# A change to a kernel

A Trainium2 kernel in raw Bass. Each change is traced through the code before it is run; then its result is given, and at the end why.

## The inputs

From the reference program:

~~~python
kernel_name = 'mk_adaln_attn_ffn_d1_seqx_r8_3b5f33'
~~~

The reference program's inputs, by name, type and shape:

~~~text
x: float32 [32, 128, 128]
cond_512: float32 [32, 64]
L0_cond_weight: float32 [128, 128]
L0_cond_bias: float32 [128]
L0_cond_affine_w: float32 [128, 64]
L0_cond_affine_b: float32 [128]
L0_attn_Wq: float32 [128, 1024]
L0_attn_Wk: float32 [128, 256]
L0_attn_Wv: float32 [128, 256]
L0_attn_Wpost: float32 [1024, 128]
L0_cond2_k_aff_w: float32 [128, 64]
L0_cond2_k_aff_b: float32 [128]
L0_cond2_k_w: float32 [128, 128]
L0_cond2_k_b: float32 [128]
L0_cond2_o_aff_w: float32 [128, 64]
L0_cond2_o_aff_b: float32 [128]
L0_cond2_o_w: float32 [128, 128]
L0_cond2_o_b: float32 [128]
L0_ffn_gate_w: float32 [8, 128]
L0_ffn_W1: float32 [8, 128, 128]
L0_ffn_b1: float32 [8, 128]
L0_ffn_W2: float32 [8, 128, 128]
L0_ffn_b2: float32 [8, 128]
~~~

## The kernel

This version passes the check below. Parts that the changes do not touch are left out, as marked.

~~~python
from contextlib import ExitStack
import numpy as np
import concourse.bass as bass
from concourse import mybir
F32 = mybir.dt.float32
BF16 = mybir.dt.bfloat16
I32 = mybir.dt.int32
ALU = mybir.AluOpType
ACT = mybir.ActivationFunctionType
AX = mybir.AxisListType
P = 128
BATCH = 32
TOKENS = BATCH * P
COND = 64
GROUPS, HPG, KEY = 4, 4, 64
HEADS = GROUPS * HPG
CHUNKS = HEADS * KEY // P
MH, MD = 16, 8
SHIFTS = MH // 2 + 1
EXPERTS = 8
CAP = int(1.25 * TOKENS / EXPERTS)
QUAD = 4
QUADS = BATCH // QUAD
CLAMP = 256.0
EPS = 1e-8
KEY_SCALE = 1.0 / KEY ** 0.5
MIX_SCALE = 1.0 / MD ** 0.5
LOOP_FROM, LOOP_TO = 4, BATCH - 2
def build(nc, xT, condT, aff_wT, aff_b, mod_wT, mod_b, wq, wk, wv, wpost, gate_wT,
          w1, b1T, w2, b2, out):
    ctx = ExitStack()
    with ctx:
        def sb(name, shape, dt=F32):
            return ctx.enter_context(nc.sbuf_tensor(name, shape, dt))
        def pb(name, shape, dt=F32):
            return ctx.enter_context(nc.psum_tensor(name, shape, dt))
        def sem(name):
            return ctx.enter_context(nc.semaphore(name))
        x_all = sb("x_all", [P, TOKENS])
        tok_all = sb("tok_all", [P, TOKENS])
        acc_all = sb("acc_all", [P, BATCH, P])
# ... lines 42 to 58 left out
        b2_rows = sb("b2_rows", [P, P // EXPERTS, P])
# ... lines 60 to 85 left out
        pair = sb("pair", [P, SHIFTS, P])
        score = sb("score", [P, MH, 2 * MH])
        h_max = sb("h_max", [P, MH])
        shifted = sb("shifted", [P, MH, MH])
        weight = sb("weight", [P, 2, MH, MH])
        h_den = sb("h_den", [P, MH])
        h_rden = sb("h_rden", [P, MH])
        mix_lo = sb("mix_lo", [P, MH // 2, P])
        mix_hi = sb("mix_hi", [P, MH // 2, P])
        mix_sum = sb("mix_sum", [P, P])
        mix = sb("mix", [P, P])
# ... lines 97 to 116 left out
        gatesT = sb("gatesT", [P, 2, P])
        w1_now = sb("w1_now", [P, P])
        b1_now = sb("b1_now", [P, 1])
        hT = sb("hT", [P, 2, QUAD * P])
        w2_run = sb("w2_run", [P, EXPERTS, P])
        gate_run = sb("gate_run", [P, EXPERTS, BATCH])
        bank_s = pb("bank_s", [P, HPG, P])
        bank_t = [pb(f"bank_t{i}", [P, HPG, P]) for i in range(2)]
        bank_a = [pb(f"bank_a{i}", [P, 512]) for i in range(2)]
        misc = [pb(f"misc{i}", [P, QUAD, P]) for i in range(3)]
        bank_e = [bank_s, misc[2]]
        bank_b = [bank_a[0], bank_a[1]]
        def att_bank(g):
            return bank_a[g % 2][:, 0:HPG * (KEY + 1)].rearrange("p (w e) -> p w e", e=KEY + 1)
        s_ld_mod, s_ld_modw, s_ld_x0, s_ld_x, s_ld_qkv = (sem("ld_mod"), sem("ld_modw"), sem("ld_x0"),
                                                         sem("ld_x"), sem("ld_qkv"))
        s_ld_post, s_ld_ffn = sem("ld_post"), sem("ld_ffn")
        s_out = sem("out_written")
        s_const, s_blank, s_zero = sem("const"), sem("blank"), sem("zero")
        s_style_mm, s_style, s_sq, s_power_mm = sem("style_mm"), sem("style"), sem("sq"), sem("power_mm")
        s_power, s_root, s_demod = sem("power"), sem("root"), sem("demod")
        s_xs, s_y_mm, s_y_raw, s_yT, s_xy = sem("xs"), sem("y_mm"), sem("y_raw"), sem("yT"), sem("xy")
        s_q_mm, s_q, s_kv_mm, s_k, s_v = sem("q_mm"), sem("q"), sem("kv_mm"), sem("k"), sem("v")
# ... lines 140 to 143 left out
        s_attT_mm, s_attT = sem("attT_mm"), sem("attT")
        s_post_mm, s_x1T, s_x1s, s_kx_mm, s_kxT = sem("post_mm"), sem("x1T"), sem("x1s"), sem("kx_mm"), sem("kxT")
        s_kxn_mm, s_kx2, s_x1n_mm, s_x1n = sem("kxn_mm"), sem("kx2"), sem("x1n_mm"), sem("x1n")
        s_pair, s_score, s_twice, s_mirror = sem("pair"), sem("score"), sem("twice"), sem("mirror")
        s_hmax, s_shifted, s_weight = sem("hmax"), sem("shifted"), sem("weight")
        s_hden, s_hrden, s_lo, s_hi = sem("hden"), sem("hrden"), sem("lo"), sem("hi")
        s_msum, s_mix, s_mixT_mm, s_mixT = sem("msum"), sem("mix"), sem("mixT_mm"), sem("mixT")
        s_o_mm, s_tok, s_tok_kept, s_log_mm, s_log = (sem("o_mm"), sem("tok"), sem("tok_kept"),
                                                      sem("log_mm"), sem("log"))
        s_rt, s_rt_exp, s_cnt_mm, s_gT_mm, s_gT = sem("rt"), sem("rt_exp"), sem("cnt_mm"), sem("gT_mm"), sem("gT")
        s_b2_mm, s_b2_copy, s_b2 = sem("b2_mm"), sem("b2_copy"), sem("b2")
        s_gate_now, s_w2_now, s_b1 = sem("gate_now"), sem("w2_now"), sem("b1")
        s_w1, s_h_mm, s_h, s_e_mm = sem("w1"), sem("h_mm"), sem("h"), sem("e_mm")
        s_e = sem("e")
        ROUTE_STEPS = {}
        def n(b):
            return b + 1
        def need(eng, s, v):
            if not (isinstance(v, int) and v <= 0):
                eng.wait_ge(s, v)
        def has(b):
            return not isinstance(b, int) or 0 <= b < BATCH
        def bank_users(bank, s):
            a, c, h, d = s + 1, s - 1, s - 2, s - 3
            return ((("q0", a, [(s_q, 2 * a + 1)]), ("q1", a, [(s_q, 2 * a + 2)]),
                     ("kv", a, [(s_v, n(a)), (s_k, 4 * n(a))]), ("y", a + 1, [(s_y_raw, n(a + 1))])),
                    (("att0", c, [(s_attT, 2 * c + 1)]), ("neg", s, [(s_neg, n(s))]), ("kx", c, [(s_kxT, n(c))]),
                     ("kxn", c, [(s_kx2, n(c))]), ("o", d, [(s_tok, n(d))])),
                    (("att1", c, [(s_attT, 2 * c + 2)]), ("post", c, [(s_x1T, n(c))]), ("mix", d, [(s_mixT, n(d))]),
                     ("x1n", c, [(s_x1n, n(c))]), ("log", d, [(s_log, n(d))])))[bank]
        def bank_free(eng, bank, s, use):
            now = bank_users(bank, s)
            at = [u[0] for u in now].index(use)
            for _, b, readers in (*reversed(now[:at]), *reversed(bank_users(bank, s - 1))):
                if has(b):
                    for sm, v in readers:
                        eng.wait_ge(sm, v)
                    return
        def slots(eng, slot):
            for s in range(-2, LOOP_FROM):
                slot(s, s % 2)
            with eng.Fori(LOOP_FROM // 2, LOOP_TO // 2) as two:
                slot(two * 2, 0)
                slot(two * 2 + 1, 1)
            for s in range(LOOP_TO, BATCH + 3):
                slot(s, s % 2)
        def col(b):
            return bass.ds(b * P, P)
        block = ctx.enter_context(nc.Block())
        @block.vector
        def _(dve):
            V = nc.vector
            V.memset(ones[:, :], 1.0).then_inc(s_zero, 1)
            V.memset(b2_rows[:, :, :], 0.0).then_inc(s_zero, 1)
            V.memset(k_pad[:, :, :, :, :], 0.0).then_inc(s_zero, 1)
            V.memset(v1[:, :, :, :], 1.0).then_inc(s_zero, 1)
            V.memset(row_max[:, :], 0.0).then_inc(s_zero, 1)
            dve.wait_ge(s_ld_modw, 16)
            V.tensor_tensor(modw_sq[:, :, :], modw_sb[:, :, :], modw_sb[:, :, :], ALU.mult).then_inc(s_sq, 1)
            dve.wait_ge(s_style, 3)
            V.tensor_tensor(style_sq[:, :, :], style[:, :, :], style[:, :, :], ALU.mult).then_inc(s_sq, 1)
            dve.wait_ge(s_power_mm, 1)
            V.tensor_scalar(power[:, :, :], misc[1][:, 0, 0:3 * BATCH].rearrange("p (m b) -> p m b", m=3),
                            EPS, None, ALU.add).then_inc(s_power, 1)
            dve.wait_ge(s_root, 1)
            V.reciprocal(inv_root[:, :, :], root[:, :, :]).then_inc(s_demod, 1)
            dve.wait_ge(s_demod, 1)
            V.tensor_tensor(newton[:, :, :], inv_root[:, :, :], inv_root[:, :, :], ALU.mult).then_inc(s_demod, 1)
            dve.wait_ge(s_demod, 2)
            V.tensor_tensor(newton[:, :, :], newton[:, :, :], power[:, :, :], ALU.mult).then_inc(s_demod, 1)
            dve.wait_ge(s_demod, 3)
            V.tensor_scalar(newton[:, :, :], newton[:, :, :], -0.5, 1.5, ALU.mult, ALU.add).then_inc(s_demod, 1)
            dve.wait_ge(s_demod, 4)
            V.tensor_tensor(demod[:, :, :], newton[:, :, :], inv_root[:, :, :], ALU.mult).then_inc(s_demod, 1)
            dve.wait_ge(s_zero, 5)
            def group_max(s, g):
                dve.wait_ge(s_s_mm, 4 * s + g + 1)
                need(dve, s_neg_mm, n(s - 1))
                V.tensor_reduce(row_max[:, HPG * g:HPG * (g + 1)], bank_s[:, :, :], AX.X,
                                ALU.max).then_inc(s_max, 1)
            def invert(s, g):
                dve.wait_ge(s_av_mm, 4 * s + g + 1)
                need(dve, s_att, 4 * s + g - 1)
                V.reciprocal(recip_den[:, g % 2, :].unsqueeze(2), att_bank(g)[:, :, KEY:KEY + 1]).then_inc(s_rden, 1)
            def normalise(s, g):
                need(dve, s_attT_mm, 2 * n(s - 1))
                dve.wait_ge(s_rden, 4 * s + g + 1)
                V.tensor_tensor(att[:, HPG * g:HPG * (g + 1), :], att_bank(g)[:, :, 0:KEY],
                                recip_den[:, g % 2, :].unsqueeze(2).to_broadcast([P, HPG, KEY]),
                                ALU.mult).then_inc(s_att, 1)
            def slot(s, j):
                a, c, h, d = s + 1, s - 1, s - 2, s - 3
                A, B, C, H, D = has(a), has(s), has(c), has(h), has(d)
# ... lines 237 to 239 left out
                if A:
                    dve.wait_ge(s_yT, n(a))
                    V.tensor_tensor(x_all[:, col(a)], x_all[:, col(a)], yT[:, :], ALU.add).then_inc(s_xy, 1)
                if D:
                    dve.wait_ge(s_weight, n(d))
                    need(dve, s_mix, n(d - 1))
                    V.tensor_tensor(mix_lo[:, :, :].rearrange("p r (h e) -> p r h e", e=MD),
                                    weight[:, jd, 0:MH // 2, :].unsqueeze(3).to_broadcast([P, MH // 2, MH, MD]),
                                    bass.AP(kx2, jd * 2 * P, [[4 * P, P], [MD, MH // 2], [MD, MH], [1, MD]]),
                                    ALU.mult).then_inc(s_lo, 1)
                if D:
                    V.tensor_reduce(h_den[:, :], weight[:, jd, :, :].rearrange("p r h -> p h r"), AX.X,
                                    ALU.add).then_inc(s_hden, 1)
                    dve.wait_ge(s_lo, 4 * d + 1)
                    V.tensor_tensor(mix_lo[:, 0:4, :], mix_lo[:, 0:4, :], mix_lo[:, 4:8, :], ALU.add).then_inc(s_lo, 1)
                if C:
                    dve.wait_ge(s_post_mm, n(c))
                    dve.wait_ge(s_xy, n(c))
                    need(dve, s_x1n_mm, n(c - 1))
                    need(dve, s_x1s, n(c - 1))
                    V.tensor_tensor(x1T[:, :], misc[2][:, 0, :], x_all[:, col(c)], ALU.add).then_inc(s_x1T, 1)
                if D:
                    dve.wait_ge(s_hden, n(d))
                    V.reciprocal(h_rden[:, :], h_den[:, :]).then_inc(s_hrden, 1)
                    dve.wait_ge(s_lo, 4 * d + 2)
                    V.tensor_tensor(mix_lo[:, 0:2, :], mix_lo[:, 0:2, :], mix_lo[:, 2:4, :], ALU.add).then_inc(s_lo, 1)
                    dve.wait_ge(s_lo, 4 * d + 3)
                    V.tensor_tensor(mix_lo[:, 0, :], mix_lo[:, 0, :], mix_lo[:, 1, :], ALU.add).then_inc(s_lo, 1)
                if D:
                    dve.wait_ge(s_lo, 4 * d + 4)
                    dve.wait_ge(s_hi, 4 * d + 4)
                    V.tensor_tensor(mix_sum[:, :], mix_lo[:, 0, :], mix_hi[:, 0, :], ALU.add).then_inc(s_msum, 1)
                    dve.wait_ge(s_hrden, n(d))
                    dve.wait_ge(s_msum, n(d))
                    need(dve, s_mixT_mm, n(d - 1))
                    V.tensor_tensor(mix[:, :].rearrange("p (h e) -> p h e", e=MD),
                                    mix_sum[:, :].rearrange("p (h e) -> p h e", e=MD),
                                    h_rden[:, :].unsqueeze(2).to_broadcast([P, MH, MD]), ALU.mult).then_inc(s_mix, 1)
                if H:
                    dve.wait_ge(s_pair, n(h))
                    need(dve, s_shifted, n(h - 1))
                    V.tensor_reduce(score[:, 0:SHIFTS, 0:MH], pair[:, :, :].rearrange("p r (h e) -> p r h e", e=MD),
                                    AX.X, ALU.add).then_inc(s_score, 1)
                if H:
                    dve.wait_ge(s_score, n(h))
                    V.tensor_copy(score[:, 1:MH // 2, MH:2 * MH], score[:, 1:MH // 2, 0:MH]).then_inc(s_twice, 1)
                if H:
                    dve.wait_ge(s_twice, n(h))
                    top = MH // 2 - 1
                    V.tensor_copy(score[:, SHIFTS:MH, 0:MH],
                                  bass.AP(score, top * (2 * MH - 1) + MH,
                                          [[2 * MH * MH, P], [-(2 * MH - 1), top], [1, MH]])).then_inc(s_mirror, 1)
                if H:
                    dve.wait_ge(s_mirror, n(h))
                    V.tensor_reduce(h_max[:, :], score[:, :, 0:MH].rearrange("p r h -> p h r"), AX.X,
                                    ALU.max).then_inc(s_hmax, 1)
                if H:
                    dve.wait_ge(s_hmax, n(h))
                    need(dve, s_weight, n(h - 1))
                    V.tensor_tensor(shifted[:, :, :], score[:, :, 0:MH],
                                    h_max[:, :].unsqueeze(1).to_broadcast([P, MH, MH]),
                                    ALU.subtract).then_inc(s_shifted, 1)
                if A:
                    dve.wait_ge(s_k, 4 * n(a))
                    need(dve, s_s_mm, 4 * n(a - 2))
                    V.tensor_copy(k16[:, ja, :, :, :], k_pad[:, ja, :, :, :]).then_inc(s_k16, 1)
                if B:
                    invert(s, 0)
                if B:
                    normalise(s, 0)
                if B:
# ... lines 311 to 323 left out
                if has(a + 1):
                    dve.wait_ge(s_y_raw, n(a + 1))
                    need(dve, s_kv_mm, n(a))
                    need(dve, s_xy, n(a))
                    V.tensor_scalar(yT[:, :], y_raw[:, :], CLAMP, -CLAMP, ALU.min, ALU.max).then_inc(s_yT, 1)
                if B:
                    invert(s, 3)
# ... lines 331 to 334 left out
            def step(ins):
                steps[0] += 1
                ins.then_inc(s_rt, 1)
                dve.wait_ge(s_rt, steps[0])
                return steps[0]
            def over_e(t):
                return t[:, :].unsqueeze(2).to_broadcast([P, BATCH, EXPERTS])
            def over_t(t):
                return t[:, :].unsqueeze(1).to_broadcast([P, BATCH, EXPERTS])
            def first_largest(src, dst):
                step(V.tensor_reduce(r_max[:, :], src[:, :, :], AX.X, ALU.max))
                step(V.tensor_tensor(cand[:, :, :], src[:, :, :], over_e(r_max), ALU.is_equal))
                step(V.tensor_tensor(cand[:, :, :], cand[:, :, :], over_t(rank8), ALU.mult))
                step(V.tensor_reduce(r_key[:, :], cand[:, :, :], AX.X, ALU.max))
                step(V.tensor_tensor(dst[:, :, :], over_t(rank8), over_e(r_key), ALU.is_equal))
# ... lines 350 to 377 left out
            step(V.tensor_tensor(t88[:, :, :], index8[:, :].unsqueeze(2).to_broadcast(wide),
                                 place[:, :].unsqueeze(1).to_broadcast(wide), ALU.is_equal))
            step(V.tensor_tensor(t88[:, :, :], t88[:, :, :], index8[:, :].unsqueeze(1).to_broadcast(wide), ALU.mult))
            step(V.tensor_reduce(order_f[:, :], t88[:, :, :], AX.X, ALU.add))
            ROUTE_STEPS["order"] = step(V.tensor_copy(order[:, :], order_f[:, :]))
            step(V.tensor_reduce(kept[:, :], keep[:, :], AX.X, ALU.add))
            step(V.tensor_scalar(n_run[:, 0:1], kept[:, :], 2.0, None, ALU.max))
            ROUTE_STEPS["n"] = step(V.tensor_scalar(n_run[:, 1:2], kept[:, :], -1.0, 1.0, ALU.add, ALU.max))
            V.memset(r_key[:, :], 0.0).then_inc(s_e, 2 * QUAD)
            runs = dve.value_load(n_run[0:1, 0:1], min_val=2, max_val=EXPERTS - 1)
            dve.wait_ge(s_b2, QUADS)
            with dve.Fori(0, runs) as k:
                with dve.Fori(0, QUADS // 2) as two:
                    q = two * 2
                    for i in range(2):
                        dve.wait_ge(s_gate_now, k + 1)
                        dve.wait_ge(s_e_mm, k * QUADS + q + i + 1)
                        for t in range(QUAD):
                            tile = (q + i) * QUAD + t
                            row = acc_all[:, bass.ds(tile, 1), :].rearrange("p a f -> p (a f)")
                            gate = gate_run[:, :, :].rearrange("p k t -> p (k t)")[:, bass.ds(k * BATCH + tile, 1)]
                            V.scalar_tensor_tensor(out=row, in0=bank_e[i][:, t, :], scalar=gate, in1=row,
                                                   op0=ALU.mult, op1=ALU.add).then_inc(s_e, 1)
        @block.sync
        def _(sp):
# ... lines 403 to 406 left out
            half = TOKENS // 2
            sp.dma_start(x_all[:, 0:QUAD * P], xT[:, 0:QUAD * P]).then_inc(s_ld_x0, 16)
            sp.dma_start(wk_sb[:, :], wk).then_inc(s_ld_qkv, 16)
            sp.dma_start(wv_sb[:, :], wv).then_inc(s_ld_qkv, 16)
            sp.dma_start(wq_sb[:, :], wq).then_inc(s_ld_qkv, 16)
            sp.dma_start(x_all[:, QUAD * P:half], xT[:, QUAD * P:half]).then_inc(s_ld_x, 16)
            sp.dma_start(x_all[:, half:TOKENS], xT[:, half:TOKENS]).then_inc(s_ld_x, 16)
            sp.dma_start(wpost_sb[:, :, :], wpost.rearrange("(c k) n -> k c n", k=P)).then_inc(s_ld_post, 16)
            sp.dma_start(gate_sb[:, :], gate_wT).then_inc(s_ld_post, 16)
# ... lines 416 to 419 left out
            for i in range(P // EXPERTS):
                sp.dma_start(b2_rows[i * EXPERTS:(i + 1) * EXPERTS, i, :], b2).then_inc(s_ld_ffn, 16)
            sp.wait_ge(s_rt, ROUTE_STEPS["n"])
            before_last = sp.value_load(n_run[0:1, 1:2], min_val=1, max_val=EXPERTS - 1)
            for q in range(QUADS):
                sp.wait_ge(s_e, before_last * (QUADS * QUAD) + (q + 3) * QUAD)
                sp.dma_start(out[q * QUAD * P:(q + 1) * QUAD * P, :].rearrange("(t p) c -> p t c", p=P),
                             acc_all[:, q * QUAD:(q + 1) * QUAD, :]).then_inc(s_out, 16)
            sp.wait_ge(s_out, 16 * QUADS)
        @block.tensor
        def _(pe):
# ... lines 431 to 444 left out
            def scores(s, j, g):
                need(pe, s_max, 4 * s + g)
                for i in range(2):
                    last = mm(bank_s[:, 2 * i:2 * i + 2, :], q16[:, j, 2 * g + i, :],
                              k16[:, j, g, :, :], start=(i == 0), stop=True, skip_group_check=True)
                last.then_inc(s_s_mm, 1)
            def scores_t(s, j, g):
                need(pe, s_prob, 4 * s + g - 1)
                for par in range(2):
                    mm(bank_t[g % 2][:, par:HPG:2, :], k_pad[:, j, g, par, :],
                       qT[:, j, 2 * g:2 * g + 2, :], start=(par == 0), stop=False, skip_group_check=True)
                for w in range(HPG):
                    last = mm(bank_t[g % 2][:, w, :], pick[:, HPG * g + w, :], neg_max[:, :],
                              start=False, stop=True, skip_group_check=True)
                last.then_inc(s_t_mm, 1)
            def attend(s, j, g):
                pe.wait_ge(s_prob, 4 * s + g + 1)
                need(pe, s_att, 4 * s + g - 1)
                for w in range(HPG):
                    last = mm(att_bank(g)[:, w, :], prob[:, g % 2, w, :], v1[:, j, g, :],
                              start=(w == 0), stop=True, skip_group_check=True)
                last.then_inc(s_av_mm, 1)
            def queries(b, half):
                for c in range(4 * half, 4 * half + 4):
                    last = mm(misc[0][:, c % 4, :], wq_sb[:, c * P:(c + 1) * P], yT[:, :],
                              start=(c % 4 == 0), stop=True, skip_group_check=True)
                last.then_inc(s_q_mm, 1)
            def att_transpose(b, half):
                pe.wait_ge(s_att, 4 * b + 2 * half + 2)
                for c in range(4 * half, 4 * half + 4):
                    last = nc.tensor.transpose(misc[1 + half][:, c % 4, :],
                                               att[:, 2 * c:2 * c + 2, :].rearrange("p h e -> p (h e)"),
                                               ident[:, :])
                last.then_inc(s_attT_mm, 1)
            def slot(s, j):
                a, c, h, d = s + 1, s - 1, s - 2, s - 3
                A, B, C, H, D = has(a), has(s), has(c), has(h), has(d)
# ... lines 482 to 511 left out
                if C:
                    bank_free(pe, 1, s, "kx")
                    pe.wait_ge(s_x1s, n(c))
                    mm(misc[1][:, 0, :], modw_sb[:, 1, :], x1s[:, :], start=True, stop=True).then_inc(s_kx_mm, 1)
                if B:
                    scores_t(s, j, 1)
# ... lines 518 to 520 left out
                if D:
                    bank_free(pe, 2, s, "mix")
                    pe.wait_ge(s_mix, n(d))
                    nc.tensor.transpose(misc[2][:, 0, :], mix[:, :], ident[:, :]).then_inc(s_mixT_mm, 1)
                if A:
                    bank_free(pe, 0, s, "kv")
# ... lines 527 to 536 left out
                if D:
                    bank_free(pe, 1, s, "o")
                    pe.wait_ge(s_mixT, n(d))
                    mm(misc[1][:, 0, :], modw_sb[:, 2, :], mixT[:, :], start=True, stop=True).then_inc(s_o_mm, 1)
                if B:
                    scores_t(s, j, 2)
# ... lines 543 to 556 left out
                if has(a + 1):
                    bank_free(pe, 0, s, "y")
                    pe.wait_ge(s_xs, n(a + 1))
                    mm(misc[0][:, 0, :], modw_sb[:, 0, :], xs[:, j, :], start=True, stop=True).then_inc(s_y_mm, 1)
                if B:
                    attend(s, j, 3)
                if D:
                    bank_free(pe, 2, s, "log")
                    pe.wait_ge(s_tok, n(d))
                    mm(misc[2][:, 0, 0:EXPERTS], tokT[:, :], gate_sb[:, :], start=True, stop=True).then_inc(s_log_mm, 1)
            slots(pe, slot)
            pe.wait_ge(s_log, BATCH)
            pe.wait_ge(s_rt, ROUTE_STEPS["count"])
            mm(misc[0][:, 0, 0:EXPERTS], ones[:, :], count[:, :], start=True, stop=True).then_inc(s_cnt_mm, 1)
            pe.wait_ge(s_rt, ROUTE_STEPS["gates"])
            for i in range(2):
                src = gates[:, i * 16:(i + 1) * 16, :].rearrange("p t e -> p (t e)")
                last = nc.tensor.transpose(misc[1][:, i, :], src, ident[:, :])
            last.then_inc(s_gT_mm, 1)
            pe.wait_ge(s_gT, 1)
            pe.wait_ge(s_ld_ffn, 16 * (3 + P // EXPERTS))
            for q in range(QUADS):
                need(pe, s_b2_copy, q - len(bank_b) + 1)
                i = q * QUAD
                mm(bank_b[q % len(bank_b)][:, :], gatesT[:, i // 16, :],
                   b2_rows[:, i % 16:i % 16 + QUAD, :].rearrange("p t f -> p (t f)"),
                   start=True, stop=True).then_inc(s_b2_mm, 1)
            def hidden(q, i):
                mm(bank_t[i][:, :, :], w1_now[:, :], tok_all[:, bass.ds(q * QUAD * P, QUAD * P)],
                   start=True, stop=True).then_inc(s_h_mm, 1)
            def output(k, q, i):
                pe.wait_ge(s_w2_now, k + 1)
                pe.wait_ge(s_h, k * QUADS + q + 1)
                pe.wait_ge(s_e, (k * QUADS + q + 1) * QUAD)
                for t in range(QUAD):
                    last = mm(bank_e[i][:, t, :], hT[:, i, t * P:(t + 1) * P],
                              w2_run[:, bass.ds(k, 1), :].rearrange("p a f -> p (a f)"),
                              start=(t == 0), stop=True, skip_group_check=True)
                last.then_inc(s_e_mm, 1)
            pe.wait_ge(s_tok_kept, BATCH)
            pe.wait_ge(s_rt, ROUTE_STEPS["n"])
            runs = pe.value_load(n_run[0:1, 0:1], min_val=2, max_val=EXPERTS - 1)
            pe.wait_ge(s_w1, 1)
            hidden(0, 0)
            hidden(1, 1)
            with pe.Fori(0, runs) as k:
                with pe.Fori(0, QUADS // 2 - 1) as two:
                    for i in range(2):
                        output(k, two * 2 + i, i)
                        hidden(two * 2 + (2 + i), i)
                for i in range(2):
                    output(k, QUADS - 2 + i, i)
                pe.wait_ge(s_w1, k + 2)
                for i in range(2):
                    hidden(i, i)
        @block.scalar
        def _(act):
            def f(out_, in_, func=ACT.Copy, **kw):
                return nc.scalar.activation(out_, in_, func, **kw)
# ... lines 616 to 618 left out
            for m in range(3):
                f(style[:, m, :], misc[0][:, 0, m * BATCH:(m + 1) * BATCH], ACT.Identity,
                  bias=affb_sb[:, m:m + 1], scale=gains[m]).then_inc(s_style, 1)
            act.wait_ge(s_power, 1)
            f(root[:, :, :], power[:, :, :], ACT.Sqrt).then_inc(s_root, 1)
            act.wait_ge(s_demod, 5)
            act.wait_ge(s_zero, 5)
            def exp_scores(s, g):
                act.wait_ge(s_t_mm, 4 * s + g + 1)
                need(act, s_av_mm, 4 * s + g - 1)
                f(prob[:, g % 2, :, :], bank_t[g % 2][:, :, :], ACT.Exp, scale=KEY_SCALE).then_inc(s_prob, 1)
            def copy_q(b, j, half):
                act.wait_ge(s_q_mm, 2 * b + half + 1)
                need(act, s_t_mm, 4 * n(b - 2))
                need(act, s_q16, n(b - 2))
                f(qT[:, j, 4 * half:4 * half + 4, :], misc[0][:, :, :]).then_inc(s_q, 1)
            def copy_att(b, half):
                need(act, s_post_mm, n(b - 1))
                act.wait_ge(s_attT_mm, 2 * b + half + 1)
                f(attT[:, 4 * half:4 * half + 4, :], misc[1 + half][:, :, :]).then_inc(s_attT, 1)
            def slot(s, j):
                a, c, h, d = s + 1, s - 1, s - 2, s - 3
                A, B, C, H, D = has(a), has(s), has(c), has(h), has(d)
                ja, jc, jh, jd = 1 - j, 1 - j, j, 1 - j
                if C:
                    copy_att(c, 0)
                    copy_att(c, 1)
                if A:
                    copy_q(a, ja, 0)
                if B:
                    act.wait_ge(s_neg_mm, n(s))
                    need(act, s_t_mm, 4 * n(s - 1))
                    f(neg_max[:, :], misc[1][:, 0, :], scale=-1.0).then_inc(s_neg, 1)
                if C:
                    act.wait_ge(s_x1T, n(c))
                    need(act, s_kx_mm, n(c - 1))
                    act.wait_ge(s_demod, 5)
                    f(x1s[:, :], x1T[:, :], scale=style[:, 1, bass.ds(c, 1)]).then_inc(s_x1s, 1)
                if B:
                    exp_scores(s, 0)
                if A:
                    copy_q(a, ja, 1)
                if C:
                    act.wait_ge(s_kx_mm, n(c))
                    need(act, s_kxn_mm, n(c - 1))
                    act.wait_ge(s_demod, 5)
                    f(kxT[:, :], misc[1][:, 0, :], ACT.Identity, scale=demod[:, 1, bass.ds(c, 1)],
                      bias=modb_sb[:, 1:2]).then_inc(s_kxT, 1)
                if B:
                    exp_scores(s, 1)
                if C:
# ... lines 670 to 672 left out
                    f(kx2[:, jc, :].rearrange("p (r f) -> p r f", r=2),
                      misc[1][:, 0:1, :].to_broadcast([P, 2, P])).then_inc(s_kx2, 1)
                if D:
                    act.wait_ge(s_mixT_mm, n(d))
                    need(act, s_o_mm, n(d - 1))
                    act.wait_ge(s_style, 3)
                    f(mixT[:, :], misc[2][:, 0, :], scale=style[:, 2, bass.ds(d, 1)]).then_inc(s_mixT, 1)
                if A:
                    act.wait_ge(s_kv_mm, n(a))
                    need(act, s_t_mm, 4 * n(a - 2))
                    need(act, s_k16, n(a - 2))
                    for src in range(2):
                        for par in range(2):
                            f(k_pad[par * KEY:(par + 1) * KEY, ja, src:GROUPS:2, par, :],
                              misc[0][src * KEY:(src + 1) * KEY, 0:2, :]).then_inc(s_k, 1)
                if A:
                    act.wait_ge(s_q, 2 * n(a))
                    need(act, s_s_mm, 4 * n(a - 2))
                    f(q16[:, ja, :, :], qT[:, ja, :, :]).then_inc(s_q16, 1)
                if H:
                    act.wait_ge(s_shifted, n(h))
                    need(act, s_mix, n(h - 2))
                    need(act, s_hi, 4 * n(h - 2))
                    f(weight[:, jh, :, :], shifted[:, :, :], ACT.Exp, scale=MIX_SCALE).then_inc(s_weight, 1)
                if A:
                    need(act, s_av_mm, 4 * n(a - 2))
                    f(v1[:, ja, :, 0:KEY],
                      misc[0][:, 2:4, :].rearrange("p a (g e) -> p (a g) e", e=KEY)).then_inc(s_v, 1)
                if B:
                    exp_scores(s, 2)
                if C:
                    act.wait_ge(s_x1n_mm, n(c))
                    act.wait_ge(s_zero, 5)
                    f(acc_all[:, bass.ds(c, 1), :].rearrange("p a f -> p (a f)"),
                      misc[2][:, 0, :]).then_inc(s_x1n, 1)
                if D:
                    act.wait_ge(s_o_mm, n(d))
                    need(act, s_log_mm, n(d - 1))
                    need(act, s_tok_kept, n(d - 1))
                    act.wait_ge(s_demod, 5)
                    f(tokT[:, :], misc[1][:, 0, :], ACT.Identity, scale=demod[:, 2, bass.ds(d, 1)],
                      bias=modb_sb[:, 2:3]).then_inc(s_tok, 1)
                if B:
                    exp_scores(s, 3)
                if has(a + 1):
                    act.wait_ge(s_y_mm, n(a + 1))
                    need(act, s_yT, n(a))
                    act.wait_ge(s_demod, 5)
                    f(y_raw[:, :], misc[0][:, 0, :], ACT.Identity, scale=demod[:, 0, bass.ds(a + 1, 1)],
                      bias=modb_sb[:, 0:1]).then_inc(s_y_raw, 1)
# ... lines 723 to 728 left out
            act.wait_ge(s_rt, ROUTE_STEPS["exp"])
            f(gates[:, :, :], rest[:, :, :], ACT.Exp).then_inc(s_rt_exp, 1)
            act.wait_ge(s_gT_mm, 1)
            f(gatesT[:, :, :], misc[1][:, 0:2, :]).then_inc(s_gT, 1)
            def set_expert(k, e):
                f(gate_run[:, bass.ds(k, 1), :].rearrange("p a t -> p (a t)"),
                  gates[:, :, bass.ds(e, 1)].rearrange("p t a -> p (t a)")).then_inc(s_gate_now, 1)
                f(w2_run[:, bass.ds(k, 1), :], w2_sb[:, bass.ds(e, 1), :]).then_inc(s_w2_now, 1)
            def set_hidden(e):
                f(b1_now[:, :], b1_sb[:, bass.ds(e, 1)]).then_inc(s_b1, 1)
                f(w1_now[:, :], w1_sb[:, bass.ds(e, 1), :].rearrange("p a f -> p (a f)")).then_inc(s_w1, 1)
            def relu(count, i):
                act.wait_ge(s_h_mm, count)
                f(hT[:, i, :], bank_t[i][:, :, :].rearrange("p t f -> p (t f)"), ACT.Relu,
                  bias=b1_now[:, :]).then_inc(s_h, 1)
            for q in range(QUADS):
                act.wait_ge(s_x1T, BATCH)
                act.wait_ge(s_b2_mm, q + 1)
                f(x_all[:, q * QUAD * P:(q + 1) * QUAD * P], bank_b[q % len(bank_b)][:, :]).then_inc(s_b2_copy, 1)
            act.wait_ge(s_ld_ffn, 16 * (3 + P // EXPERTS))
            act.wait_ge(s_rt, ROUTE_STEPS["n"])
            e = act.value_load(order[0:1, 0:1], min_val=0, max_val=EXPERTS - 1)
            set_hidden(e)
            set_expert(0, e)
            runs = act.value_load(n_run[0:1, 0:1], min_val=2, max_val=EXPERTS - 1)
            act.wait_ge(s_b1, 1)
            for i in range(2):
                relu(i + 1, i)
            with act.Fori(0, runs) as k:
                e = act.value_load(order[0:1, bass.ds(k + 1, 1)], min_val=0, max_val=EXPERTS - 1)
                set_expert(k + 1, e)
                with act.Fori(0, QUADS // 2 - 1) as two:
                    for i in range(2):
                        relu(k * QUADS + two * 2 + (3 + i), i)
                act.wait_ge(s_h, k * QUADS + QUADS)
                act.wait_ge(s_b2, QUADS)
                set_hidden(e)
                act.wait_ge(s_b1, k + 2)
                for i in range(2):
                    relu(k * QUADS + (QUADS + 1 + i), i)
        @block.gpsimd
        def _(pool):
            G = nc.gpsimd
            G.memset(ident[:, :], 0.0).then_inc(s_blank, 1)
            G.memset(pick[:, :, :], 0.0).then_inc(s_blank, 1)
            pool.wait_ge(s_blank, 2)
            G.affine_select(out=ident[:, :], in_=ident[:, :], compare_op=ALU.not_equal, fill=1.0, base=0,
                            pattern=[[-1, P]], channel_multiplier=1).then_inc(s_const, 1)
            G.affine_select(out=pick[:, :, :], in_=pick[:, :, :], compare_op=ALU.not_equal, fill=1.0, base=0,
                            pattern=[[-1, HEADS], [0, P]], channel_multiplier=1).then_inc(s_const, 1)
            pool.wait_ge(s_style, 3)
            def slot(s, j):
                a, c, h, d = s + 1, s - 1, s - 2, s - 3
                A, B, C, H, D = has(a), has(s), has(c), has(h), has(d)
                ja, jc, jh, jd = 1 - j, 1 - j, j, 1 - j
                def xs_of(b, jb):
                    need(pool, s_y_mm, n(b - 2))
                    pool.wait_ge(s_style, 3)
                    G.tensor_tensor(xs[:, jb, :], x_all[:, col(b)],
                                    style[:, 0, bass.ds(b, 1)].to_broadcast([P, P]), ALU.mult).then_inc(s_xs, 1)
                if D:
                    pool.wait_ge(s_weight, n(d))
                    need(pool, s_msum, n(d - 1))
                    G.tensor_tensor(mix_hi[:, :, :].rearrange("p r (h e) -> p r h e", e=MD),
                                    weight[:, jd, MH // 2:MH, :].unsqueeze(3).to_broadcast([P, MH // 2, MH, MD]),
                                    bass.AP(kx2, jd * 2 * P + MD * MH // 2,
                                            [[4 * P, P], [MD, MH // 2], [MD, MH], [1, MD]]),
                                    ALU.mult).then_inc(s_hi, 1)
                    for i, r in enumerate((4, 2, 1)):
                        pool.wait_ge(s_hi, 4 * d + i + 1)
                        G.tensor_tensor(mix_hi[:, 0:r, :], mix_hi[:, 0:r, :], mix_hi[:, r:2 * r, :],
                                        ALU.add).then_inc(s_hi, 1)
                if C:
                    pool.wait_ge(s_kx2, n(c))
                    need(pool, s_score, n(c - 1))
                    G.tensor_tensor(pair[:, :, :],
                                    bass.AP(kx2, jc * 2 * P, [[4 * P, P], [0, SHIFTS], [1, P]]),
                                    bass.AP(kx2, jc * 2 * P, [[4 * P, P], [MD, SHIFTS], [1, P]]),
                                    ALU.mult).then_inc(s_pair, 1)
                if isinstance(s, int) and s == -2:
                    pool.wait_ge(s_ld_x0, 16)
                if isinstance(s, int) and s + 2 == QUAD:
                    pool.wait_ge(s_ld_x, 32)
                if has(s + 2):
                    xs_of(s + 2, j)
                if D:
                    pool.wait_ge(s_tok, n(d))
                    pool.wait_ge(s_ld_x0, 16)
                    G.tensor_copy(tok_all[:, col(d)], tokT[:, :]).then_inc(s_tok_kept, 1)
                if isinstance(s, int) and s == 0:
                    for e in range(EXPERTS):
                        G.memset(index8[:, e:e + 1], float(e))
                        last = G.memset(rank8[:, e:e + 1], float(EXPERTS - e))
                    last.then_inc(s_const, 1)
            slots(pool, slot)
            for q in range(QUADS):
                pool.wait_ge(s_x1n, BATCH)
                pool.wait_ge(s_b2_copy, q + 1)
                t = acc_all[:, q * QUAD:(q + 1) * QUAD, :].rearrange("p t f -> p (t f)")
                G.tensor_tensor(t, t, x_all[:, q * QUAD * P:(q + 1) * QUAD * P], ALU.add).then_inc(s_b2, 1)
_INS = ("xT", "condT", "aff_wT", "aff_b", "mod_wT", "mod_b", "wq", "wk", "wv", "wpost", "gate_wT",
        "w1", "b1T", "w2", "b2")
def kernel(x, cond_512, L0_cond_weight, L0_cond_bias, L0_cond_affine_w, L0_cond_affine_b, L0_attn_Wq,
           L0_attn_Wk, L0_attn_Wv, L0_attn_Wpost, L0_cond2_k_aff_w, L0_cond2_k_aff_b, L0_cond2_k_w,
           L0_cond2_k_b, L0_cond2_o_aff_w, L0_cond2_o_aff_b, L0_cond2_o_w, L0_cond2_o_b, L0_ffn_gate_w,
           L0_ffn_W1, L0_ffn_b1, L0_ffn_W2, L0_ffn_b2):
    import concourse.bacc as bacc
    from concourse.bass_utils import run_bass_kernel_spmd
    arrays = {
        "xT": np.asarray(x).reshape(TOKENS, P).T,
        "condT": np.asarray(cond_512).T,
        "aff_wT": np.stack([np.asarray(w).T for w in (L0_cond_affine_w, L0_cond2_k_aff_w, L0_cond2_o_aff_w)], 1),
        "aff_b": np.stack([np.asarray(w) for w in (L0_cond_affine_b, L0_cond2_k_aff_b, L0_cond2_o_aff_b)], 1),
        "mod_wT": np.stack([np.asarray(w).T for w in (L0_cond_weight, L0_cond2_k_w, L0_cond2_o_w)], 1),
        "mod_b": np.stack([np.asarray(w) for w in (L0_cond_bias, L0_cond2_k_b, L0_cond2_o_b)], 1),
        "wq": L0_attn_Wq, "wk": L0_attn_Wk, "wv": L0_attn_Wv, "wpost": L0_attn_Wpost,
        "gate_wT": np.asarray(L0_ffn_gate_w).T,
        "w1": L0_ffn_W1, "b1T": np.asarray(L0_ffn_b1).T, "w2": L0_ffn_W2, "b2": L0_ffn_b2,
    }
    arrays = {k: np.ascontiguousarray(v) for k, v in arrays.items()}
    nc = bacc.Bacc("TRN2", target_bir_lowering=False, num_devices=1)
    ins = [nc.dram_tensor(f"in_{k}", arrays[k].shape, mybir.dt.from_np(arrays[k].dtype),
                          kind="ExternalInput").ap() for k in _INS]
    out = nc.dram_tensor("out", (TOKENS, P), F32, kind="ExternalOutput").ap()
    build(nc, *ins, out)
    result = run_bass_kernel_spmd(nc, [{f"in_{k}": arrays[k] for k in _INS}], core_ids=[0])
    return result.results[0]["out"].reshape(BATCH, P, P)
~~~

## The check

Each version is built for the chip and then run in the instruction-level simulator with its race detector on. The run must end, and the outputs must be finite and agree with the reference within bounds. A version can fail by a data race, a semaphore race, a deadlock, NaN or inf, wrong values, a read of memory that it has not written, or a refusal by the build. The simulator fills memory that was never written with NaN and refuses most reads of bytes that still belong to an earlier tile.

## Change 1, to the kernel above

~~~diff
--- before.py
+++ after.py
@@ -125,7 +125,7 @@
         bank_a = [pb(f"bank_a{i}", [P, 512]) for i in range(2)]
         misc = [pb(f"misc{i}", [P, QUAD, P]) for i in range(3)]
         bank_e = [bank_s, misc[2]]
-        bank_b = [bank_a[0], bank_a[1]]
+        bank_b = [b[:, :].rearrange("p (t f) -> p t f", f=P) for b in bank_a] + [b[:, :, :] for b in bank_t]
         def att_bank(g):
             return bank_a[g % 2][:, 0:HPG * (KEY + 1)].rearrange("p (w e) -> p w e", e=KEY + 1)
         s_ld_mod, s_ld_modw, s_ld_x0, s_ld_x, s_ld_qkv = (sem("ld_mod"), sem("ld_modw"), sem("ld_x0"),
@@ -151,7 +151,7 @@
         s_o_mm, s_tok, s_tok_kept, s_log_mm, s_log = (sem("o_mm"), sem("tok"), sem("tok_kept"),
                                                       sem("log_mm"), sem("log"))
         s_rt, s_rt_exp, s_cnt_mm, s_gT_mm, s_gT = sem("rt"), sem("rt_exp"), sem("cnt_mm"), sem("gT_mm"), sem("gT")
-        s_b2_mm, s_b2_copy, s_b2 = sem("b2_mm"), sem("b2_copy"), sem("b2")
+        s_b2_mm, s_b2 = sem("b2_mm"), sem("b2")
         s_gate_now, s_w2_now, s_b1 = sem("gate_now"), sem("w2_now"), sem("b1")
         s_w1, s_h_mm, s_h, s_e_mm = sem("w1"), sem("h_mm"), sem("h"), sem("e_mm")
         s_e = sem("e")
@@ -187,6 +187,8 @@
                 slot(two * 2 + 1, 1)
             for s in range(LOOP_TO, BATCH + 3):
                 slot(s, s % 2)
+        def late(s):
+            return isinstance(s, int) and s > BATCH
         def col(b):
             return bass.ds(b * P, P)
         block = ctx.enter_context(nc.Block())
@@ -265,40 +267,48 @@
                     V.tensor_tensor(mix_lo[:, 0:2, :], mix_lo[:, 0:2, :], mix_lo[:, 2:4, :], ALU.add).then_inc(s_lo, 1)
                     dve.wait_ge(s_lo, 4 * d + 3)
                     V.tensor_tensor(mix_lo[:, 0, :], mix_lo[:, 0, :], mix_lo[:, 1, :], ALU.add).then_inc(s_lo, 1)
-                if D:
-                    dve.wait_ge(s_lo, 4 * d + 4)
-                    dve.wait_ge(s_hi, 4 * d + 4)
-                    V.tensor_tensor(mix_sum[:, :], mix_lo[:, 0, :], mix_hi[:, 0, :], ALU.add).then_inc(s_msum, 1)
-                    dve.wait_ge(s_hrden, n(d))
-                    dve.wait_ge(s_msum, n(d))
-                    need(dve, s_mixT_mm, n(d - 1))
-                    V.tensor_tensor(mix[:, :].rearrange("p (h e) -> p h e", e=MD),
-                                    mix_sum[:, :].rearrange("p (h e) -> p h e", e=MD),
-                                    h_rden[:, :].unsqueeze(2).to_broadcast([P, MH, MD]), ALU.mult).then_inc(s_mix, 1)
-                if H:
-                    dve.wait_ge(s_pair, n(h))
-                    need(dve, s_shifted, n(h - 1))
-                    V.tensor_reduce(score[:, 0:SHIFTS, 0:MH], pair[:, :, :].rearrange("p r (h e) -> p r h e", e=MD),
-                                    AX.X, ALU.add).then_inc(s_score, 1)
-                if H:
-                    dve.wait_ge(s_score, n(h))
-                    V.tensor_copy(score[:, 1:MH // 2, MH:2 * MH], score[:, 1:MH // 2, 0:MH]).then_inc(s_twice, 1)
-                if H:
-                    dve.wait_ge(s_twice, n(h))
-                    top = MH // 2 - 1
-                    V.tensor_copy(score[:, SHIFTS:MH, 0:MH],
-                                  bass.AP(score, top * (2 * MH - 1) + MH,
-                                          [[2 * MH * MH, P], [-(2 * MH - 1), top], [1, MH]])).then_inc(s_mirror, 1)
-                if H:
-                    dve.wait_ge(s_mirror, n(h))
-                    V.tensor_reduce(h_max[:, :], score[:, :, 0:MH].rearrange("p r h -> p h r"), AX.X,
-                                    ALU.max).then_inc(s_hmax, 1)
-                if H:
-                    dve.wait_ge(s_hmax, n(h))
-                    need(dve, s_weight, n(h - 1))
-                    V.tensor_tensor(shifted[:, :, :], score[:, :, 0:MH],
-                                    h_max[:, :].unsqueeze(1).to_broadcast([P, MH, MH]),
-                                    ALU.subtract).then_inc(s_shifted, 1)
+                def mixed():
+                    if D:
+                        dve.wait_ge(s_lo, 4 * d + 4)
+                        dve.wait_ge(s_hi, 4 * d + 4)
+                        V.tensor_tensor(mix_sum[:, :], mix_lo[:, 0, :], mix_hi[:, 0, :], ALU.add).then_inc(s_msum, 1)
+                        dve.wait_ge(s_hrden, n(d))
+                        dve.wait_ge(s_msum, n(d))
+                        need(dve, s_mixT_mm, n(d - 1))
+                        V.tensor_tensor(mix[:, :].rearrange("p (h e) -> p h e", e=MD),
+                                        mix_sum[:, :].rearrange("p (h e) -> p h e", e=MD),
+                                        h_rden[:, :].unsqueeze(2).to_broadcast([P, MH, MD]), ALU.mult).then_inc(s_mix, 1)
+                def head_scores():
+                    if H:
+                        dve.wait_ge(s_pair, n(h))
+                        need(dve, s_shifted, n(h - 1))
+                        V.tensor_reduce(score[:, 0:SHIFTS, 0:MH], pair[:, :, :].rearrange("p r (h e) -> p r h e", e=MD),
+                                        AX.X, ALU.add).then_inc(s_score, 1)
+                    if H:
+                        dve.wait_ge(s_score, n(h))
+                        V.tensor_copy(score[:, 1:MH // 2, MH:2 * MH], score[:, 1:MH // 2, 0:MH]).then_inc(s_twice, 1)
+                    if H:
+                        dve.wait_ge(s_twice, n(h))
+                        top = MH // 2 - 1
+                        V.tensor_copy(score[:, SHIFTS:MH, 0:MH],
+                                      bass.AP(score, top * (2 * MH - 1) + MH,
+                                              [[2 * MH * MH, P], [-(2 * MH - 1), top], [1, MH]])).then_inc(s_mirror, 1)
+                    if H:
+                        dve.wait_ge(s_mirror, n(h))
+                        V.tensor_reduce(h_max[:, :], score[:, :, 0:MH].rearrange("p r h -> p h r"), AX.X,
+                                        ALU.max).then_inc(s_hmax, 1)
+                    if H:
+                        dve.wait_ge(s_hmax, n(h))
+                        need(dve, s_weight, n(h - 1))
+                        V.tensor_tensor(shifted[:, :, :], score[:, :, 0:MH],
+                                        h_max[:, :].unsqueeze(1).to_broadcast([P, MH, MH]),
+                                        ALU.subtract).then_inc(s_shifted, 1)
+                if late(s):
+                    head_scores()
+                    mixed()
+                else:
+                    mixed()
+                    head_scores()
                 if A:
                     dve.wait_ge(s_k, 4 * n(a))
                     need(dve, s_s_mm, 4 * n(a - 2))
@@ -385,6 +395,10 @@
             ROUTE_STEPS["n"] = step(V.tensor_scalar(n_run[:, 1:2], kept[:, :], -1.0, 1.0, ALU.add, ALU.max))
             V.memset(r_key[:, :], 0.0).then_inc(s_e, 2 * QUAD)
             runs = dve.value_load(n_run[0:1, 0:1], min_val=2, max_val=EXPERTS - 1)
+            for q in range(QUADS):
+                dve.wait_ge(s_b2_mm, q + 1)
+                t = acc_all[:, q * QUAD:(q + 1) * QUAD, :]
+                V.tensor_tensor(t, t, bank_b[q % len(bank_b)], ALU.add).then_inc(s_b2, 1)
             dve.wait_ge(s_b2, QUADS)
             with dve.Fori(0, runs) as k:
                 with dve.Fori(0, QUADS // 2) as two:
@@ -576,10 +590,10 @@
             pe.wait_ge(s_gT, 1)
             pe.wait_ge(s_ld_ffn, 16 * (3 + P // EXPERTS))
             for q in range(QUADS):
-                need(pe, s_b2_copy, q - len(bank_b) + 1)
+                need(pe, s_b2, q - len(bank_b) + 1)
                 i = q * QUAD
-                mm(bank_b[q % len(bank_b)][:, :], gatesT[:, i // 16, :],
-                   b2_rows[:, i % 16:i % 16 + QUAD, :].rearrange("p t f -> p (t f)"),
+                mm(bank_b[q % len(bank_b)], gatesT[:, i // 16, :],
+                   b2_rows[:, i % 16:i % 16 + QUAD, :],
                    start=True, stop=True).then_inc(s_b2_mm, 1)
             def hidden(q, i):
                 mm(bank_t[i][:, :, :], w1_now[:, :], tok_all[:, bass.ds(q * QUAD * P, QUAD * P)],
@@ -597,6 +611,7 @@
             pe.wait_ge(s_rt, ROUTE_STEPS["n"])
             runs = pe.value_load(n_run[0:1, 0:1], min_val=2, max_val=EXPERTS - 1)
             pe.wait_ge(s_w1, 1)
+            pe.wait_ge(s_b2, QUADS)
             hidden(0, 0)
             hidden(1, 1)
             with pe.Fori(0, runs) as k:
@@ -640,6 +655,14 @@
                 a, c, h, d = s + 1, s - 1, s - 2, s - 3
                 A, B, C, H, D = has(a), has(s), has(c), has(h), has(d)
                 ja, jc, jh, jd = 1 - j, 1 - j, j, 1 - j
+                def head_weights():
+                    if H:
+                        act.wait_ge(s_shifted, n(h))
+                        need(act, s_mix, n(h - 2))
+                        need(act, s_hi, 4 * n(h - 2))
+                        f(weight[:, jh, :, :], shifted[:, :, :], ACT.Exp, scale=MIX_SCALE).then_inc(s_weight, 1)
+                if late(s):
+                    head_weights()
                 if C:
                     copy_att(c, 0)
                     copy_att(c, 1)
@@ -689,11 +712,8 @@
                     act.wait_ge(s_q, 2 * n(a))
                     need(act, s_s_mm, 4 * n(a - 2))
                     f(q16[:, ja, :, :], qT[:, ja, :, :]).then_inc(s_q16, 1)
-                if H:
-                    act.wait_ge(s_shifted, n(h))
-                    need(act, s_mix, n(h - 2))
-                    need(act, s_hi, 4 * n(h - 2))
-                    f(weight[:, jh, :, :], shifted[:, :, :], ACT.Exp, scale=MIX_SCALE).then_inc(s_weight, 1)
+                if not late(s):
+                    head_weights()
                 if A:
                     need(act, s_av_mm, 4 * n(a - 2))
                     f(v1[:, ja, :, 0:KEY],
@@ -741,10 +761,6 @@
                 act.wait_ge(s_h_mm, count)
                 f(hT[:, i, :], bank_t[i][:, :, :].rearrange("p t f -> p (t f)"), ACT.Relu,
                   bias=b1_now[:, :]).then_inc(s_h, 1)
-            for q in range(QUADS):
-                act.wait_ge(s_x1T, BATCH)
-                act.wait_ge(s_b2_mm, q + 1)
-                f(x_all[:, q * QUAD * P:(q + 1) * QUAD * P], bank_b[q % len(bank_b)][:, :]).then_inc(s_b2_copy, 1)
             act.wait_ge(s_ld_ffn, 16 * (3 + P // EXPERTS))
             act.wait_ge(s_rt, ROUTE_STEPS["n"])
             e = act.value_load(order[0:1, 0:1], min_val=0, max_val=EXPERTS - 1)
@@ -761,7 +777,7 @@
                     for i in range(2):
                         relu(k * QUADS + two * 2 + (3 + i), i)
                 act.wait_ge(s_h, k * QUADS + QUADS)
-                act.wait_ge(s_b2, QUADS)
+                act.wait_ge(s_demod, 5)
                 set_hidden(e)
                 act.wait_ge(s_b1, k + 2)
                 for i in range(2):
@@ -821,11 +837,6 @@
                         last = G.memset(rank8[:, e:e + 1], float(EXPERTS - e))
                     last.then_inc(s_const, 1)
             slots(pool, slot)
-            for q in range(QUADS):
-                pool.wait_ge(s_x1n, BATCH)
-                pool.wait_ge(s_b2_copy, q + 1)
-                t = acc_all[:, q * QUAD:(q + 1) * QUAD, :].rearrange("p t f -> p (t f)")
-                G.tensor_tensor(t, t, x_all[:, q * QUAD * P:(q + 1) * QUAD * P], ALU.add).then_inc(s_b2, 1)
 _INS = ("xT", "condT", "aff_wT", "aff_b", "mod_wT", "mod_b", "wq", "wk", "wv", "wpost", "gate_wT",
         "w1", "b1T", "w2", "b2")
 def kernel(x, cond_512, L0_cond_weight, L0_cond_bias, L0_cond_affine_w, L0_cond_affine_b, L0_attn_Wq,
~~~

### Trace

1. The hunks in order.
 - `bank_b` grows from two views to four: `bank_a[0..1]` as [128,4,128] and `bank_t[0..1]`.
 - `s_b2_copy` is dropped.
 - `late(s)` is added.
 - DVE slot: the D block (`mix_sum`, `mix`) and the H blocks (`score`, `h_max`, `shifted`) become `mixed()` and `head_scores()`, swapped when `late(s)`.
 - DVE tail: eight adds `acc_all += bank_b`, incrementing `s_b2`.
 - PE: the b2 matmuls wait on `s_b2` and use 3-D operands, and `s_b2 >= 8` is awaited before `hidden(0, 0)`.
 - ACT slot: the `weight` Exp moves to the front when late.
 - ACT tail: the copies into `x_all` are removed, and a wait on `s_b2` becomes one on `s_demod`.
 - Pool tail: the adds are removed, with their waits on `s_x1n` and `s_b2_copy`.

2. Views and operands. `bank_a` is [128,512] fp32, so "p (t f)" with f=128 gives [128,4,128]. `bank_t` is [128,4,128] already. Each is 2048 bytes, one bank. The matmul writes 512 columns from `b2_rows[:, i % 16:i % 16 + QUAD, :]`, also 4x128. For q=0..7, i%16 is 0,4,8,12,0,4,8,12 and i//16 is 0 four times, then 1. The DVE add has one PSUM input and one SBUF input and writes SBUF, which the Trainium skill's PSUM page allows (at most one tensor input from PSUM). Input and output `t` coincide exactly. The operands are legal.

3. When is `late` true? For the symbolic s of the Fori, `isinstance(s, int)` is False. The integer slots end at 34, so s=33 and s=34 are late. At s=33: A, B and C are false, h=31 gives H, and d=30 gives D. At s=34: H is false and D has d=31. So only s=33 really changes order.

4. Could DVE slot 33 hang? `head_scores` waits:
 - `s_pair >= 32`, from Pool slot 32 (c=31). That needs `s_kx2 >= 32` from ACT slot 32 and `s_score >= 31` from DVE slot 32.
 - `s_shifted >= 31`, already incremented by DVE.
 - `s_weight >= 31`, from ACT slot 32, where s=32 is not late and h=30.

 None of these comes from slot 33 of another engine. `mixed()` then waits `s_lo >= 124`, `s_hi >= 124` (Pool slot 33, which needs `s_weight >= 31` and `s_msum >= 30`), `s_hrden`, and `s_mixT_mm >= 30`. No cycle is found.

5. ACT slot 33 now begins with `act.wait_ge(s_shifted, 32)`, `s_mix >= n(29) = 30` and `s_hi >= 4*30 = 120`. Shifted 32 is DVE's `head_scores` of slot 33, which now precedes `mixed()`. The earlier DVE work in that slot (`mix_lo`, `h_den`, `h_rden`) needs only weight 31. After the Exp, ACT waits `s_mixT_mm >= 31`; PE gets `s_mix` 31 from `mixed()`, which needs nothing from ACT slot 33. The chain runs one way. In slot 34, `head_weights` emits nothing.

6. Is `weight` overwritten too early? At s=33, j=1, so jh=1. Plane 1 was last read for d=29 in slot 32 (j=0, jd=1) by three instructions. The `mix_lo` product is before `s_lo`, which DVE awaits before `mix`. `h_den` is before `s_hden`, then `s_hrden`, then `mix`. Pool's `mix_hi` product is covered by `s_hi` 120. `s_mix >= 30` covers the first two. The readers of d=30 use jd=0, the other plane. `shifted`, read by Exp h=30, is guarded by `s_weight >= 31`. Both hazards are ordered.

7. The other buffers crossed by the swap: `mixed` touches `mix_lo`, `mix_hi`, `mix_sum`, `mix` and `h_rden`; `head_scores` touches `pair`, `score`, `h_max` and `shifted`. The sets are disjoint. In slot 34, `mix_lo` is rewritten after `need(dve, s_mix, 31)`, so it follows the mixed reads. The DVE lines 311 to 334 are partly left out; the swap does not alter them.

8. Does DVE's new write of `acc_all` follow ACT's writes of `x1n`? The removed Pool wait was `s_x1n >= 32`, and DVE has no direct wait. PE slot 32 runs "log" for d=29. In `bank_users(2, 32)` the entry just before log is x1n with c=31, so `bank_free` waits `s_x1n >= 32`. PE issues b2 matmuls only after that, and their attached increments reach `dve.wait_ge(s_b2_mm, q + 1)`. The path ACT to PE to DVE orders all 32 tiles.

9. First use of the four banks by b2, q=0..3. `need` skips for values <= 0. `bank_a` was last read by DVE's `normalise`; `att_transpose(31, 1)` waited `s_att >= 128`, which is every one. `invert` reads precede their `normalise` through `s_rden`. `bank_t` was last read by `exp_scores`; `attend(31, 3)` waited `s_prob >= 128`. So nobody still reads these banks, and no bank collision can come from there.

10. Bank reuse. q=4 waits `s_b2 >= 1` (add 0 done with `bank_a[0]`), q=5 waits 2, q=7 waits 4. At q=7 the bank is `bank_t[1]`, read by add 3, and `s_b2` 4 is its increment. While PE writes bank q, DVE reads another bank. Each matmul has start=True over its full bank, so old bits and data do not matter.

11. The handover to the expert loop. `hidden(0, 0)` writes `bank_t[0]`, last read by add 6, and `hidden(1, 1)` writes `bank_t[1]`, read by add 7. `pe.wait_ge(s_b2, QUADS)` means 8, so both are finished. `output` uses `bank_s` and `misc[2]`, outside `bank_b`. DVE's own wait `s_b2 >= 8` precedes the first `scalar_tensor_tensor`, closing the same-engine read after write on `acc_all`.

12. Deadlock in the tail? DVE finishes routing ("count", "exp", "gates", "n"), then waits `s_b2_mm`. PE's b2 part needs `s_gT` from ACT and `s_ld_ffn`. ACT copies `gatesT` without any wait on `s_b2`. PE then awaits `s_w1` from ACT, which after the `gatesT` copy and `s_ld_ffn` needs only `ROUTE_STEPS["n"]`, incremented before the adds. All advance. `s_b2` has one incrementing engine, DVE, and `s_b2_mm` only PE.

13. ACT's replaced wait: what did `s_b2 >= 8` protect before `set_hidden(e)`? That writes `b1_now` and `w1_now`. At k=0 `s_h >= 8` means eight relus are done, each after `s_h_mm`, so all eight `hidden` reads of `w1_now` are done; at k=6 it is 56. The `s_b2` wait is not needed for these, and `s_demod >= 5` was met long ago. `set_expert(k + 1, e)` writes plane k+1, at most 7, inside EXPERTS.

14. `x_all` lost its late writer and its late Pool reader together, and the dropped wait `s_x1T >= 32` served that writer. SP's output waits count `s_e`: 8 from the memset plus 4 per quad, so quad q of the last run ends at 32*before_last + 4*(q+3), unchanged. The adds precede those `s_e` increments on DVE through the `s_b2` wait. No printed or listed use of `s_b2_copy` remains.

15. Weighing. No printed line leads to a fault. The sum is the same: x1n plus gates times b2, then the experts. The riskiest new access is DVE's write of `acc_all` without its own `s_x1n` wait, closed by the PE `bank_free` for "log" in slot 32. Next is the reuse of `bank_t`, closed by `pe.wait_ge(s_b2, QUADS)`. The forecast is a pass.

Verdict before the run: it passes the check (chance of passing: 91 in 100).

### Result

The version passed the check.

## Why change 1 passed

A near version deadlocked:

~~~text
DeadlockException: Deadlock detected!
simulate(): machine quiescent with 37 timeline(s) still parked — deadlock:
  Core 0: PE waits for ACT, ACT waits for DVE, DVE waits for PE.
  The program has branches, so an instruction said to be still to come may never run.
  Core 0: PE is stuck at I-2174 (Matmult, kernel.py:517): attT (Sem140) is 62 and must be >= 64. ACT I-3032 (Activation, kernel.py:630) would add 1, but comes 3 instructions after I-3028, where ACT is stuck; 1 more instruction would add to it.
  Core 0: ACT is stuck at I-3028 (EventSemaphore, just before kernel.py:630): shifted (Sem155) is 3
~~~

From that version to this one:

~~~diff
--- before.py
+++ after.py
@@ -189,5 +189,5 @@
                 slot(s, s % 2)
         def late(s):
-            return isinstance(s, int) and s >= BATCH
+            return isinstance(s, int) and s > BATCH
         def col(b):
             return bass.ds(b * P, P)
~~~

The riskiest place is ACT slot 33, where the Exp into `weight` now comes first, behind `act.wait_ge(s_shifted, n(h))`. What keeps it live is `s > BATCH`: at s=33, c=32 fails `has`, so ACT has no `copy_att` behind that wait and DVE has no `x1T` block in front of `head_scores()`. What DVE runs first there needs `s_weight` 31, an increment from ACT slot 32.

The near version used `s >= BATCH`, so slot 32 (c=31, h=30) was late too. ACT then waited for `s_shifted` 31 before `copy_att(31, 0)` and `copy_att(31, 1)`. DVE reaches `head_scores()` only after the `x1T` block and its `dve.wait_ge(s_post_mm, n(c))`, value 32. The message shows the PE Matmult, likely the post one, with `attT` 62 needing 64: exactly those two copies are missing. That is the printed cycle PE, ACT, DVE. The rule comes from the code and the message: a wait hoisted on an in-order engine must not stand before an increment that its own producer needs.

In the tail, `bank_free(pe, 2, s, "log")` waits `s_x1n` 32 before any b2 matmul, and `pe.wait_ge(s_b2, QUADS)` protects `bank_t` before `hidden(0, 0)`.

On a chip. No chip run of this version is shown, and a pass in the simulator leaves that open.

The trace in hindsight. The forecast was right. Steps 3 to 5 decided it: late slots are 33 and 34, C is false in both, and the waits 32, 30 and 120 in ACT slot 33 are met without that slot. The trace recorded that C is false but did not name it as the reason the hoisted Exp is safe; the near run shows that it is. Steps 8 and 9 (`s_x1n` 32, `s_att` 128, `s_prob` 128), step 10 (`s_b2` 1, 2, 4) and step 14's count recompute. Step 7 leaned in part on left-out DVE lines, and the PE post block behind steps 4 and 5 is unprinted. The pass settles in the simulator that no cycle or race remains there.

To carry over. When a block with a wait is moved to the front of a pipeline slot on an in-order engine, list for each slot in which the move applies the increments now behind that wait, and check that the awaited producer needs none of them; the first and last slots, where blocks drop out, decide the bound.
